# A change to a kernel

A Trainium2 kernel in raw Bass. Each change is traced through the code before it is run; then its result is given, and at the end why.

## The inputs

The reference program's inputs, by name, type and shape:

~~~text
x: float32 [4, 512, 512]
ctx_1024: float32 [4, 1601, 256]
pos_1xS: int32 [1, 512]
mask_BxS_ik0: int32 [4, 512]
L0_xattn_W_mem: float32 [512, 256]
L0_xattn_W_gate: float32 [512, 1024]
L0_xattn_b_gate: float32 [512]
L0_xattn_norm_w: float32 [512]
L1_xattn_ln_in_w: float32 [512]
L1_xattn_ln_post_attn_w: float32 [512]
L1_xattn_ln_post_cross_w: float32 [512]
L1_xattn_v_qkv: float32 [512, 1536]
L1_xattn_l_qkv: float32 [512, 1536]
L1_xattn_v_dense: float32 [512, 512]
L1_xattn_l_dense: float32 [512, 512]
L1_xattn_cq_w: float32 [512, 256]
L1_xattn_ckv_w: float32 [256, 512]
L1_xattn_cdense_w: float32 [256, 512]
L1_xattn_v_gate: float32 [512, 1376]
L1_xattn_v_up: float32 [512, 1376]
L1_xattn_v_down: float32 [1376, 512]
L1_xattn_l_gate: float32 [512, 1376]
L1_xattn_l_up: float32 [512, 1376]
L1_xattn_l_down: float32 [1376, 512]
~~~

## The kernel

This version passes the check below. Parts that the changes do not touch are left out, as marked.

~~~python
import concourse.bass as bass
from concourse import mybir
from contextlib import ExitStack
B, S, D = 4, 512, 512
KEYS, E = 1601, 256
P = 128
DT, ET, ST = D // P, E // P, S // P
KT = -(-KEYS // P)
KEY_TILES = [(i * P, min(P, KEYS - i * P)) for i in range(KT)]
KEY_BANKS = [(i * S, min(S, KEYS - i * S)) for i in range(-(-KEYS // S))]
KPAD = KEYS + KEYS % 2
NH, HD, CHD = 16, 32, 16
# ... lines 13 to 18 left out
def program(nc, t, out):
# ... lines 20 to 24 left out
    ones_d = scratch("ones_rows", [NH // 2, KPAD])
    k_heads_d = scratch("cross_k_by_part", [B, 2, ET * P, KPAD])
    q_heads_d = scratch("cross_q_by_part", [B, 2, ET * P, S])
    sums_d, shift_d = scratch("sums_by_head", [2, 4, S]), scratch("shift_by_head", [2, 4 * ST, P])
    inverse_d = scratch("inverse_sums", [2, P, NH // 4 * ST])
# ... lines 30 to 33 left out
    vs_d = scratch("self_v_by_group", [B, NH // 4, P, ST, P])
    att_d = scratch("self_rows_by_batch", [B, P, NH // 4, S])
# ... lines 36 to 38 left out
    with ExitStack() as keep:
        made = {}
        def sb(name, shape, dt=f32, ctx=keep):
            made[name] = made.get(name, 0) + 1
            return ctx.enter_context(nc.sbuf_tensor(f"{name}_{made[name]}" if made[name] > 1 else name, shape, dt))
# ... lines 44 to 63 left out
        def stage(names):
            ctx = ExitStack()
            sems = [ctx.enter_context(nc.semaphore(n)) for n in names.split()]
            return ctx, sems
        ctx, sems = stage("s_one s_const s_st s_pos s_hot s_tab s_w s_ms s_wm s_w12 s_w12c")
        s_one, s_const, s_st, s_pos, s_hot, s_tab, s_w, s_ms, s_wm, s_w12, s_w12c = sems
# ... lines 70 to 155 left out
        def split_w(dve, n, s_loaded, s_high, s_split, s_used, rows=P, width=512):
# ... lines 157 to 175 left out
        def memory_attention(b, early, cn, xh, xl, early_v):
            NB = len(KEY_BANKS)
            NU = DT + ET * NB
# ... lines 179 to 187 left out
            with ctx:
# ... lines 189 to 194 left out
                shift = sb("shift", [P, ST, P], f32r, ctx=ctx)
                pT = sb("pT", [P, 3, S], ctx=ctx)
                acc = sb("acc", [P, S], ctx=ctx)
                rq = sb("rq", [P, ST], ctx=ctx)
# ... lines 199 to 204 left out
                with nc.Block() as block:
# ... lines 206 to 220 left out
                    def _(act):
# ... lines 222 to 230 left out
                        for kt, (k0, kn) in enumerate(KEY_TILES):
                            act.wait_ge(s["s_sc"], kt + 1)
                            if kt >= 3:
                                act.wait_ge(s["s_pv"], kt - 2)
                                act.wait_ge(s["s_acc"], kt - 2)
                            nc.scalar.activation(pT[0:kn, kt % 3, :], ps[0:kn, 4 + kt % 3, :], ACT.Exp,
                                                 scale=float(D) ** -0.5).then_inc(s["s_exp"], 1)
                    @block.gpsimd
                    def _(pool):
                        for kt, (k0, kn) in enumerate(KEY_TILES):
                            pool.wait_ge(s["s_exp"], kt + 1)
# ... lines 242 to 248 left out
                    def _(dve):
# ... lines 250 to 261 left out
                        for q in range(ST):
# ... lines 263 to 267 left out
                            nc.vector.tensor_scalar(shift[:, q, :], neg_ident[:, :], row_max[:, q:q + 1], None,
                                                    ALU.mult).then_inc(s["s_dg"], 1)
# ... lines 270 to 273 left out
                        nc.vector.tensor_tensor(out=keep_expert[:, 1, 0:S - 1], in0=one[:, 0:S - 1], in1=one[:, 1:S],
                                                op=ALU.mult).then_inc(s["s_k"], 1)
# ... lines 276 to 284 left out
                        nc.vector.reciprocal(rq[:, :], ps[:, 7, 0:ST]).then_inc(s["s_cn"], 1)
# ... lines 286 to 302 left out
                    def _(pe):
                        for k in range(DT):
                            pe.wait_ge(s["s_ws"], k + 1)
                            pe.wait_ge(s["s_tl"], k + 1)
                            for e in range(ET):
                                cut = slice(e * P, (e + 1) * P)
# ... lines 309 to 326 left out
                        def scores(kt):
                            k0, kn = KEY_TILES[kt]
                            if kt >= 3:
                                pe.wait_ge(s["s_exp"], kt - 2)
# ... lines 331 to 336 left out
                            last.then_inc(s["s_sc"], 1)
# ... lines 338 to 340 left out
                        for kt, (k0, kn) in enumerate(KEY_TILES):
                            if kt + 2 < KT:
                                scores(kt + 2)
                            pe.wait_ge(s["s_exp"], kt + 1)
# ... lines 345 to 347 left out
                            last.then_inc(s["s_pv"], 1)
                        def gate_from_x(k):
                            pe.wait_ge(s["s_ws"], DT + k + 1)
                            for j in range(DT):
                                cut = slice(j * P, (j + 1) * P)
# ... lines 353 to 370 left out
        NORM_SEMS = "s_sq s_ss s_ln s_ex s_rs s_kp s_nh s_n s_nhi s_nlo "
        class Norm:
# ... lines 373 to 384 left out
            def sums(self, pe):
# ... lines 386 to 391 left out
            def roots(self, act):
                s = self.s
                for n in range(self.NS):
                    act.wait_ge(s["s_ss"], n + 1)
                    if n:
                        act.wait_ge(s["s_rs"], 2)
# ... lines 398 to 404 left out
            def apply(self, dve):
                s, rs, outs, full = self.s, self.rs, self.outs, self.full
                dve.wait_ge(s["s_ex"], 1)
                if self.NS == 2:
                    nc.vector.tensor_tensor(out=self.sums2[:, :], in0=rs[0], in1=rs[0], op=ALU.mult).then_inc(s["s_rs"], 1)
                    dve.wait_ge(s["s_ss"], 2)
                    dve.wait_ge(s["s_rs"], 1)
                    nc.vector.tensor_tensor(out=self.sums2[:, :], in0=self.sums2[:, :], in1=ps[:, self.bank + 1, :],
                                            op=ALU.mult).then_inc(s["s_rs"], 1)
                    for k in range(DT):
                        nc.vector.scalar_tensor_tensor(out=h[:, k, :], in0=h[:, k, :], scalar=cols[:, 0, k:k + 1],
                                                       in1=rs[0], op0=ALU.mult, op1=ALU.mult).then_inc(s["s_nh"], 1)
# ... lines 417 to 419 left out
                if len(outs) == 2:
                    for e in range(2):
                        nc.vector.tensor_tensor(out=self.kept[:, e, :], in0=rs[-1], in1=keep_expert[:, e, :],
                                                op=ALU.mult).then_inc(s["s_kp"], 1)
# ... lines 424 to 426 left out
                for n in range(len(tiles) + 1):
                    if n < len(tiles):
# ... lines 429 to 431 left out
                        nc.vector.scalar_tensor_tensor(out=full[:, n % 2, :], in0=h[:, k, :],
                                                       scalar=cols[:, self.w, k:k + 1], in1=by[e],
                                                       op0=ALU.mult, op1=ALU.mult).then_inc(s["s_n"], 1)
# ... lines 435 to 440 left out
        STACK = 3 * HD
        def gate_qkv(b, early, cn, early_v):
            names = ("s_c s_b s_eg s_g s_x s_xh s_xl s_sq s_sum s_ss s_rs s_tab s_h s_qf s_rot s_t1 s_rp s_rh s_rl s_rc s_rcc "
                     "s_vn s_up " + WSEMS)
# ... lines 445 to 453 left out
            with ctx:
# ... lines 455 to 465 left out
                with nc.Block() as block:
                    @block.sync
                    def _(sp):
                        for n in range(3 * G):
                            g, e, k = n // G, n % G // DT, n % DT
                            load_w(sp, n, weights[e][k * P:(k + 1) * P, g * D:(g + 1) * D], wl, s["s_ws"])
                            if n == RAW - 1:
                                sp.dma_start(keep_d[:, b, :].rearrange("e (a n) -> a e n", a=1), keep_expert[0:1, :, :])\
                                    .then_inc(s["s_up"], 16)
                                sp.dma_start(early_d[b], early_v[:, :]).then_inc(s["s_up"], 16)
                        sp.wait_ge(s["s_h"], DT)
                        sp.dma_start(gated_d[b], h[:, :, :]).then_inc(s["s_up"], 16)
                        for c in range(2 * DT):
                            dst, k = qs_d if c < DT else ks_d, c % DT
                            for part, rows, ready in ((0, hi, "s_rh"), (1, lo, "s_rl")):
                                sp.wait_ge(s[ready], c + 1)
                                sp.dma_start(dst[b, part, k * P:(k + 1) * P, :], rows[c].bitcast(f32)).then_inc(s["s_up"], 16)
                        sp.wait_ge(s["s_vn"], ST)
                        for g in range(NH // 4):
                            sp.dma_start(vs_d[b, g], v_nat[:, :, g * P:(g + 1) * P]).then_inc(s["s_up"], 16)
                        sp.wait_ge(s["s_up"], 16 * (3 + 4 * DT + NH // 4))
                    @block.scalar
                    def _(act):
# ... lines 489 to 503 left out
                        for n, (rs, src) in enumerate(((rs0, ps[:, bank[0], :]), (rs1, rs1[:, :]))):
# ... lines 505 to 508 left out
                            nc.scalar.activation(rs[:, :], src, ACT.Ln, bias=eps_col[:, 0:1], scale=1.0 / D).then_inc(s["s_rs"], 1)
                            act.wait_ge(s["s_rs"], 2 * n + 1)
                            nc.scalar.activation(rs[:, :], rs[:, :], ACT.Exp, scale=-0.5).then_inc(s["s_rs"], 1)
# ... lines 512 to 523 left out
                    def _(pool):
# ... lines 525 to 531 left out
                        for c in range(2 * DT):
# ... lines 533 to 537 left out
                            nc.gpsimd.tensor_tensor(out=t1[:, c % 2, :], in0=plain[:, c, :], in1=cos_r, op=ALU.mult)\
                                .then_inc(s["s_t1"], 1)
                    @block.vector
                    def _(dve):
# ... lines 542 to 548 left out
                        def fuse(j):
                            dve.wait_ge(s["s_eg"], j + 1)
                            dve.wait_ge(s["s_b"], j + 1)
                            nc.vector.tensor_tensor(out=eg[:, j, :], in0=eg[:, j, :], in1=ps[:, MC_BANKS[j], :], op=ALU.mult)\
# ... lines 553 to 556 left out
                        def mask_x(n):
# ... lines 558 to 562 left out
                            nc.vector.scalar_tensor_tensor(out=full[:, n % 2, :], in0=h[:, k, :], scalar=w_both[:, k:k + 1],
                                                           in1=keep_expert[:, e, :], op0=ALU.mult, op1=ALU.mult).then_inc(s["s_x"], 1)
# ... lines 565 to 569 left out
                        def second_sums():
                            dve.wait_ge(s["s_rs"], 2)
                            nc.vector.tensor_tensor(out=rs1[:, :], in0=rs0[:, :], in1=rs0[:, :], op=ALU.mult).then_inc(s["s_tab"], 1)
                            dve.wait_ge(s["s_ss"], 2)
                            dve.wait_ge(s["s_tab"], 1)
                            nc.vector.tensor_tensor(out=rs1[:, :], in0=rs1[:, :], in1=ps[:, bank[1], :], op=ALU.mult)\
                                .then_inc(s["s_tab"], 1)
                        def tables():
                            dve.wait_ge(s["s_rs"], 4)
                            nc.vector.tensor_tensor(out=rs1[:, :], in0=rs1[:, :], in1=rs0[:, :], op=ALU.mult).then_inc(s["s_tab"], 1)
                            dve.wait_ge(s["s_tab"], 3)
                            nc.vector.tensor_tensor(out=cos_r, in0=cos_t[:, :], in1=rs1[:, :], op=ALU.mult).then_inc(s["s_tab"], 1)
                            nc.vector.tensor_tensor(out=sin_r, in0=sin_t[:, :], in1=rs1[:, :], op=ALU.mult).then_inc(s["s_tab"], 1)
# ... lines 583 to 607 left out
                        for k in range(DT):
                            nc.vector.scalar_tensor_tensor(out=h[:, k, :], in0=h[:, k, :], scalar=cols[:, 0, k:k + 1],
                                                           in1=rs0[:, :], op0=ALU.mult, op1=ALU.mult).then_inc(s["s_h"], 1)
                        for n in range(2 * G, 2 * G + 2):
                            split(n)
                        for c in range(2 * DT + 1):
                            if c < 2 * DT:
# ... lines 615 to 617 left out
                                nc.vector.tensor_tensor(out=t2[:, c % 2, :], in0=ps[:, GATE_BANKS[c % 4], :], in1=sin_r,
                                                        op=ALU.mult).then_inc(s["s_rp"], 1)
# ... lines 620 to 632 left out
                    def _(pe):
                        for j in range(DT):
                            cut = slice(j * P, (j + 1) * P)
                            for k in range(ET):
                                last = three(ps[:, GATE_BANKS[j], :], w_hi[:, k, cut], w_lo[:, k, cut], cn_h[:, k, :], cn_l[:, k, :],
                                             False, k == ET - 1)
                            last.then_inc(s["s_c"], 1)
                        for j in range(DT):
                            cut = slice(j * P, (j + 1) * P)
                            for k in range(ET):
                                last = three(ps[:, MC_BANKS[j], :], w_hi[:, ET + k, cut], w_lo[:, ET + k, cut],
                                             cn_h[:, k, :], cn_l[:, k, :], k == 0, k == ET - 1)
                            last.then_inc(s["s_b"], 1)
                        def project(n, t0):
# ... lines 647 to 658 left out
                            wide = slice(t0 if e else 0, S)
                            for j in range(DT):
                                cut = slice(j * P, (j + 1) * P)
                                if g < 2:
                                    last = three(ps[:, bank[g * DT + j], wide], w_hi[:, n % SPLIT, cut], w_lo[:, n % SPLIT, cut],
                                                 xh_[:, k, wide], xl_[:, k, wide], first, end, skip_group_check=True)
                                elif (j + 1) * P > wide.start:
                                    last = three(ps[:, MC_BANKS[j], :], xh_[:, k, cut], xl_[:, k, cut],
                                                 w_hi[:, n % SPLIT, :], w_lo[:, n % SPLIT, :], first, end, skip_group_check=True)
                            last.then_inc(s["s_wu"], 1)
                        def rotate(c):
                            pe.wait_ge(s["s_qf"], c + 1)
                            if c == 0:
                                pe.wait_ge(s["s_rs"], 1)
# ... lines 673 to 678 left out
                        def run(t0):
                            for n in range(G + DT):
                                project(n, t0)
                            for n in range(2):
                                pe.wait_ge(s["s_sum"], (n + 1) * (DT - 1))
                                pe.wait_ge(s["s_qf"], n + 1)
                                nc.tensor.matmul(ps[:, bank[n], :], ones[:, :], sq[n][:, 0, :], start=True, stop=True)\
                                    .then_inc(s["s_ss"], 1)
                            for n in range(G + DT, 2 * G):
                                project(n, t0)
                            for c in range(DT):
                                rotate(c)
                            for n in range(2 * G, 2 * G + DT):
                                project(n, t0)
                                rotate(DT + n - 2 * G)
                            pe.wait_ge(s["s_rp"], 2 * DT + 1)
                            pe.wait_ge(s["s_tab"], 3)
                            for a in range(ST):
                                last = nc.tensor.matmul(ps[:, GATE_BANKS[0], a:a + 1], rs1[0:1, a * P:(a + 1) * P], ones[0:1, 0:1],
                                                        start=True, stop=True)
                            last.then_inc(s["s_rc"], 1)
                            for n in range(2 * G + DT, 3 * G):
                                project(n, t0)
                        for_v_tokens(early_v, run)
                clear(sems)
        def self_side_work(groups, steps, maxima, lead):
            feed = [("max", 0, i) for i in range(maxima)] + [("turn", 0)]
            for g in range(1, groups):
                units = [("max", g, i) for i in range(maxima)]
                feed += units[:2] + [("turn", g - 1)] * (g > 1) + units[2:]
            feed.append(("turn", groups - 1))
            first = maxima + 1 + lead
# ... lines 711 to 728 stand in the diff
            GB, SCALE = NH // 4, float(HD) ** -0.5
            NG = B * GB
            max_units = [(0, 0, 4), (1, 0, 2), (1, 2, 2)] + [(q, j, 1) for q in (2, 3) for j in range(4)]
            score_units = [(kt, j, 1) for kt in (0, 1) for j in range(4)] + [(2, 0, 2), (2, 2, 2), (3, 0, 4)]
            NU = len(score_units)
            ends = {i: kt for i, (kt, j, n) in enumerate(score_units) if j + n == 4}
            start, by_step = self_side_work(NG, NU, len(max_units), 8)
            order = start + [o for now in by_step for o in now]
            banked = [o for o in order if o[0] in ("max", "turn")]
            place = {o: n for n, o in enumerate(banked)}
            VALUES, SUMS, SCORES = 3, 4, 5
            with ctx:
                k_r, q_r = sb("k_ring", [P, RING * 4, S], f32r, ctx=ctx), sb("q_ring", [P, RING * 4, S], f32r, ctx=ctx)
                v_r = sb("v_ring", [P, RING, ST, P], ctx=ctx)
                row_max = sb("row_max_s", [P, 2, 4, ST], ctx=ctx)
# ... lines 744 to 759 stand in the diff
                            for ring, src, parts in ((q_r, qs_d, (0, 0, 1)), (k_r, ks_d, (0, 1, 0))):
# ... lines 761 to 813 stand in the diff
                            act.wait_ge(s["s_pv"], ST * (g + 1))
                            if g >= 2:
                                act.wait_ge(s["s_at"], g - 1)
                            nc.scalar.activation(osb[:, g % 2, :, :], ps[:, VALUES:SUMS + 1, :], ACT.Copy).then_inc(s["s_ob"], 1)
                        for v in range(NG * NU):
                            g, i = divmod(v, NU)
                            kt, j, n = score_units[i]
                            u, width = g * ST + kt, S - kt * P
                            act.wait_ge(s["s_sc"], v + 1)
                            if u >= 3 and j == 0:
                                act.wait_ge(s["s_pv"], u - 2)
                            nc.scalar.activation(pT[:, u % 3, j:j + n, 0:width], heads_of(ps[:, SCORES + v % 3, :], n, width),
                                                 ACT.Exp, scale=SCALE).then_inc(s["s_exp"], 1)
                            if g and i == 2:
                                keep_sums(g - 1)
                        keep_sums(NG - 1)
                    @block.vector
                    def _(dve):
# ... lines 832 to 841 stand in the diff
                                if o[0] == "turn" and g >= 2:
                                    dve.wait_ge(s["s_so"], 16 * (g - 1))
                                dve.wait_ge(s["s_fill"], n + 1)
                                if o[0] == "max":
                                    q, j, heads = max_units[o[2]]
                                    nc.vector.tensor_reduce(out=row_max[:, g % 2, j:j + heads, q],
                                                            in_=heads_of(bank, heads, (q + 1) * P), axis=AX.X, op=ALU.max)\
# ... lines 849 to 854 stand in the diff
                            if o not in place:
                                return
                            n, g = place[o], o[1]
                            bank = ps[:, n % 3, :]
                            if n >= 3:
                                pe.wait_ge(s["s_used"], n - 2)
                            if o[0] == "max":
                                q, j, heads = max_units[o[2]]
                                width, cut, at = (q + 1) * P, slice(q * P, (q + 1) * P), 4 * (g % RING) + j
                                if o[2] == 0:
                                    pe.wait_ge(s_kq[g % RING], 16 * KQ_LOADS * (g // RING + 1))
                                nc.tensor.matmul(heads_of(bank, heads, width)[:, :, cut], ident_b[:, :], mask_qk[:, 0:heads, :],
                                                 start=True, stop=False, skip_group_check=True)
                                for m in range(heads):
                                    last = nc.tensor.matmul(bank[:, m * width:(m + 1) * width], q_r[0:STACK, at + m, cut],
                                                            k_r[0:STACK, at + m, 0:width], start=False, stop=m == heads - 1,
                                                            skip_group_check=True)
                            else:
                                pe.wait_ge(s["s_used"], place["max", g, len(max_units) - 1] + 1)
                                last = nc.tensor.matmul(bank[0:4 * ST, 0:P],
                                                        row_max[:, g % 2, :, :].rearrange("p j q -> p (j q)"), neg_ident[:, :],
                                                        start=True, stop=True)
                            last.then_inc(s["s_fill"], 1)
                        def scores(v):
                            g, i = divmod(v, NU)
                            kt, j, heads = score_units[i]
                            width, cut, at = S - kt * P, slice(kt * P, (kt + 1) * P), 4 * (g % RING) + j
                            bank = ps[:, SCORES + v % 3, :]
                            if v == 0:
                                pe.wait_ge(s["s_one"], 16)
                            if i == 0:
                                pe.wait_ge(s["s_sh"], 16 * (g + 1))
                            if v >= 3:
                                pe.wait_ge(s["s_exp"], v - 2)
                            nc.tensor.matmul(heads_of(bank, heads, width)[:, :, 0:P], ident_b[:, :], mask_kq[:, 0:heads, :],
                                             start=True, stop=False, skip_group_check=True)
                            for m in range(heads):
                                last = nc.tensor.matmul(bank[:, m * width:(m + 1) * width], k_r[0:STACK + 1, at + m, cut],
                                                        q_r[0:STACK + 1, at + m, kt * P:S], start=False, stop=m == heads - 1,
                                                        skip_group_check=True)
                            last.then_inc(s["s_sc"], 1)
                        def values(v):
# ... lines 897 to 901 left out
                            pe.wait_ge(s["s_exp"], v + 1)
                            if kt == 0:
                                pe.wait_ge(s_vr[g % RING], 16 * (g // RING + 1))
                                if g:
                                    pe.wait_ge(s["s_ob"], g)
                            for m in range(4):
                                nc.tensor.matmul(ps[m * HD:(m + 1) * HD, VALUES, kt * P:S],
                                                 v_r[:, g % RING, kt, m * HD:(m + 1) * HD], pT[:, u % 3, m, 0:width],
                                                 start=kt == 0, stop=kt == ST - 1)
                            for m in range(4):
                                last = nc.tensor.matmul(ps[m * HD:(m + 1) * HD, SUMS, kt * P:S], ones[:, 0:HD],
                                                        pT[:, u % 3, m, 0:width], start=kt == 0, stop=kt == ST - 1)
                            last.then_inc(s["s_pv"], 1)
# ... lines 915 to 918 left out
                        for v in range(NG * NU):
                            todo = [o for o in by_step[v] if o in place]
# ... lines 921 to 930 left out
        def add_projection(b, tiles, early_v):
# ... lines 932 to 936 left out
            with ctx:
                att, own = sb("att_in", [P, DT, S], ctx=ctx), sb("own", [P, 2, 2, S], ctx=ctx)
                ah, al = (sb(f"att_{n}", [P, 2, DT, S], f32r, ctx=ctx) for n in ("h", "l"))
                with nc.Block() as block:
                    @block.sync
                    def _(sp):
                        for k in range(DT):
                            sp.dma_start(att[:, k, :], att_d[b, :, k, :]).then_inc(s["s_att"], 16)
                            if k == 0:
                                for e in range(2):
                                    sp.dma_start(keep_expert[:, e, :], keep_d[e, b].rearrange("(o n) -> o n", o=1).broadcast_to((P, S)))\
# ... lines 948 to 968 left out
                    def _(dve):
                        def mask_rows(n):
# ... lines 971 to 975 left out
                            nc.vector.tensor_tensor(out=own[:, k % 2, e, :], in0=att[:, k, :], in1=keep_expert[:, e, :],
                                                    op=ALU.mult).then_inc(s["s_own"], 1)
# ... lines 978 to 985 left out
                    def _(pe):
                        def run(t0):
                            for n in range(NW):
                                k, e = divmod(n, 2)
                                wide = slice(t0 if e else 0, S)
                                pe.wait_ge(s["s_ws"], n + 1)
                                pe.wait_ge(s["s_low"], n + 1)
                                for j in range(DT):
                                    cut = slice(j * P, (j + 1) * P)
                                    last = three(ps[:, j, wide], w_hi[:, n % SPLIT, cut], w_lo[:, n % SPLIT, cut],
# ... lines 996 to 1001 left out
        def cross_projections(b):
            names = "s_c s_th s_tl s_k s_h s_l s_v s_vc s_q s_qh s_ql s_up s_ms " + NORM_SEMS + WSEMS
# ... lines 1004 to 1006 left out
            NB, RING = len(KEY_BANKS), 7
# ... lines 1008 to 1011 left out
            with ctx:
# ... lines 1013 to 1019 left out
                with nc.Block() as block:
                    @block.sync
                    def _(sp):
# ... lines 1023 to 1028 left out
                        sp.dma_start(h_d[b], h[:, :, :]).then_inc(s["s_up"], 16)
                        sp.wait_ge(s["s_vc"], KT)
                        for g in range(NH // 4):
                            sp.dma_start(v_heads_d[b, g], v_aug[:, :, 4 * g:4 * g + 4, :]).then_inc(s["s_up"], 16)
                        for o, i in made[KT:]:
                            if o == "k":
                                c, (k0, kn) = i // NB, KEY_BANKS[i % NB]
                                kn += kn % 2
                                for part, src, ready in ((0, hi, "s_h"), (1, lo, "s_l")):
                                    sp.wait_ge(s[ready], i + 1)
                                    sp.dma_start(k_heads_d[b, part, c * P:(c + 1) * P, k0:k0 + kn],
                                                 src[:, c, k0:k0 + kn].bitcast(f32)).then_inc(s["s_up"], 16)
                            else:
                                for part, src, ready in ((0, q_hi, "s_qh"), (1, q_lo, "s_ql")):
                                    sp.wait_ge(s[ready], i + 1)
                                    sp.dma_start(q_heads_d[b, part, i * P:(i + 1) * P, :], src[:, i, :].bitcast(f32))\
                                        .then_inc(s["s_up"], 16)
                        sp.wait_ge(s["s_up"], 16 * (1 + NH // 4 + 2 * ET * NB + 2 * ET))
# ... lines 1047 to 1105 left out
                    def _(pe):
# ... lines 1107 to 1110 left out
                        norm2.sums(pe)
                        pe.wait_ge(s["s_ws"], ET)
                        pe.wait_ge(s["s_tl"], len(units))
                        for n, (o, i) in enumerate(made):
# ... lines 1115 to 1121 left out
                            elif o == "k":
                                c, (k0, kn) = i // NB, KEY_BANKS[i % NB]
                                kn += kn % 2
                                cut = slice(c * P, (c + 1) * P)
                                for e in range(ET):
                                    last = three(ps[:, bank[o, i], 0:kn], w_hi[:, e, cut], w_lo[:, e, cut],
                                                 ch[:, e, k0:k0 + kn], cl[:, e, k0:k0 + kn], e == 0, e == ET - 1)
                                last.then_inc(s["s_k"], 1)
                            else:
# ... lines 1131 to 1133 left out
                                for k in range(DT):
                                    cut = slice(k % 2 * E + i * P, k % 2 * E + (i + 1) * P)
                                    last = three(ps[:, bank[o, i], :], w_hi[:, ET + k // 2, cut], w_lo[:, ET + k // 2, cut],
# ... lines 1137 to 1139 left out
        def cross_side_work(groups, steps, maxima, lead):
            feed = [("max", 0, i) for i in range(maxima)] + [("turn", 0)]
            for g in range(1, groups):
                units = [("max", g, i) for i in range(maxima)]
                feed += units[:2] + [("turn", g - 1)] * (g > 1) + units[2:]
            feed.append(("turn", groups - 1))
            first = maxima + 1 + lead
            start, feed, given, by_step = feed[:first], feed[first:], 0, []
            for u in range(groups * steps):
                g, kt = divmod(u, steps)
                now = []
                if g and kt == 7:
                    now.append(("flip", g - 1))
                due = -(-(u + 1) * (maxima + 1) // steps)
                while feed and given < due:
                    now.append(feed.pop(0))
                    given += 1
                by_step.append(now)
            early = [("dense", b, j) for b in range(groups // 4 - 1) for j in range(4)]
            by_step.append([("flip", groups - 1)] + early + [("dense", groups // 4 - 1, j) for j in range(4)])
            return start, by_step
        def cross_attention(h_all):
            RING, KQ_LOADS = 3, 12
            names = ("s_zero s_kq0 s_kq1 s_kq2 s_v0 s_v1 s_v2 s_one s_cw s_ch s_cl s_hin s_fill s_used s_rm s_sh s_sc s_exp "
                     "s_pv s_ob s_rs s_rq s_so s_ro s_rb s_at s_ac s_high s_low")
            ctx, sems = stage(names)
            s = dict(zip(names.split(), sems))
            s_kq, s_vr = ([s[f"{n}{i}"] for i in range(RING)] for n in ("s_kq", "s_v"))
            GB, SCALE = NH // 4, float(CHD) ** -0.5
            NG = B * GB
            PAIRS, QUARTERS = 2, len(MAX_STARTS)
            UNITS = PAIRS * ST * QUARTERS
            start, by_step = cross_side_work(NG, KT, UNITS, 12)
            order = start + [o for now in by_step for o in now]
            banked = [o for o in order if o[0] in ("max", "turn", "dense")]
            place = {o: n for n, o in enumerate(banked)}
            with ctx:
                k_r = sb("kx_ring", [P, RING, 2, KPAD], f32r, ctx=ctx)
                q_r = sb("qx_ring", [P, RING, 2, S], f32r, ctx=ctx)
                v_r = sb("vx_ring", [P, RING, KT, 4, CHD + 1], ctx=ctx)
# ... lines 1180 to 1182 left out
                shift = sb("shift_x", [4 * ST, 2, P], ctx=ctx, dt=f32r)
                pT = sb("pT_x", [P, 3, 4, S], ctx=ctx)
                osb, att = sb("osb_x", [P, 2, S], ctx=ctx), sb("att_x", [P, S], ctx=ctx)
                sums, rq = sb("sums_x", [P, 4 * ST], ctx=ctx), sb("rq_x", [P, 4 * ST], ctx=ctx)
                rq_rows = sb("rq_rows", [P, S], ctx=ctx)
                pairs = sb("att_pairs", [P, 2, S], ctx=ctx)
                ah, al = sb("cross_h", [P, NG // 2, S], f32r, ctx=ctx), sb("cross_l", [P, NG // 2, S], f32r, ctx=ctx)
                with nc.Block() as block:
                    @block.sync
                    def _(sp):
                        def load_keys(g):
                            b, i, r0 = g // GB, g % RING, g % GB * 4 * CHD
                            if g >= RING:
                                sp.wait_ge(s["s_sc"], 4 * KT * (g - RING + 1))
                            else:
                                sp.wait_ge(s["s_zero"], 2 * (g + 1))
                            for ring, src in ((q_r, q_heads_d), (k_r, k_heads_d)):
                                for par in range(2):
                                    for r in range(3):
                                        rows = slice(par * STEP + r * CHD, par * STEP + (r + 1) * CHD)
                                        part = src[b, (r // 2 if ring is q_r else r % 2), r0:r0 + 4 * CHD, :]
                                        heads = part.rearrange("(a two r) n -> two r a n", two=2, r=CHD)
                                        sp.dma_start(ring[rows, i, :, :].bitcast(f32), heads[par]).then_inc(s_kq[i], 16)
                        def load_values(g):
                            if g >= RING:
                                sp.wait_ge(s["s_pv"], KT * (g - RING + 1))
                            sp.dma_start(v_r[:, g % RING, :, :, :], v_heads_d[g // GB, g % GB]).then_inc(s_vr[g % RING], 16)
# ... lines 1210 to 1215 left out
                        for par in range(2):
                            row = par * STEP + SHIFT
                            sp.dma_start(k_r[row:row + 1, :, :, :].bitcast(f32).rearrange("o i a n -> o (i a) n"),
                                         ones_d[0:2 * RING].rearrange("(o h) n -> o h n", o=1)).then_inc(s["s_one"], 16)
# ... lines 1220 to 1226 left out
                        sp.wait_ge(s["s_hin"], 16 * B * DT)
                    @block.gpsimd
                    def _(pool):
                        def shifts(g):
                            pool.wait_ge(s["s_used"], place["turn", g] + 1)
                            pool.dma_start(shift_d[g % 2], shift[:, g % 2, :].bitcast(f32)).then_inc(s["s_so"], 16)
                            pool.wait_ge(s["s_so"], 16 * (g + 1))
                            heads = shift_d[g % 2].rearrange("(a two q) n -> two a (q n)", two=2, q=ST)
                            pool.dma_start(q_r[SHIFT:P:STEP, g % RING, :, :].bitcast(f32), heads).then_inc(s["s_sh"], 16)
                        def scale_rows(g):
                            pool.wait_ge(s["s_ob"], g + 1)
                            if g:
                                pool.wait_ge(s["s_rq"], g)
                            pool.dma_start(sums_d[g % 2], osb[CHD:P:HD, g % 2, :]).then_inc(s["s_ro"], 16)
                            pool.wait_ge(s["s_ro"], 16 * (2 * g + 1))
                            pool.dma_start(sums[:, :], sums_d[g % 2].rearrange("j (c n) -> (j c) n", n=4 * ST)).then_inc(s["s_rs"], 16)
                            pool.wait_ge(s["s_rq"], g + 1)
                            pool.dma_start(inverse_d[g % 2], rq[:, :]).then_inc(s["s_ro"], 16)
                            pool.wait_ge(s["s_ro"], 16 * (2 * g + 2))
                            if g:
                                pool.wait_ge(s["s_at"], g)
                            for j in range(4):
                                pool.dma_start(rq_rows[j * HD:(j + 1) * HD, :],
                                               inverse_d[g % 2, j * HD:(j + 1) * HD, :].rearrange("(o c) n -> o (c n)", o=1)
                                               .broadcast_to((HD, S))).then_inc(s["s_rb"], 16)
                        def pack(g):
                            pool.wait_ge(s["s_rb"], 64 * (g + 1))
                            if g:
                                pool.wait_ge(s["s_ac"], 64 * g)
                            nc.gpsimd.tensor_tensor(out=att[:, :], in0=osb[:, g % 2, :], in1=rq_rows[:, :], op=ALU.mult)\
                                .then_inc(s["s_at"], 1)
                            pool.wait_ge(s["s_at"], g + 1)
# ... lines 1259 to 1282 left out
                    def _(act):
                        def keep_sums(g):
                            act.wait_ge(s["s_pv"], KT * (g + 1))
                            if g >= 2:
                                act.wait_ge(s["s_at"], g - 1)
                            nc.scalar.activation(osb[:, g % 2, :], ps[:, 4, :], ACT.Copy).then_inc(s["s_ob"], 1)
# ... lines 1289 to 1294 left out
                        for u in range(NG * KT):
                            g, kt = divmod(u, KT)
                            kn = KEY_TILES[kt][1]
                            for j in range(4):
                                v = 4 * u + j
                                act.wait_ge(s["s_sc"], v + 1)
                                if u >= 3 and j == 0:
                                    act.wait_ge(s["s_pv"], u - 2)
                                nc.scalar.activation(pT[0:kn, u % 3, j, :], ps[0:kn, 5 + v % 3, :], ACT.Exp, scale=SCALE)\
                                    .then_inc(s["s_exp"], 1)
# ... lines 1305 to 1311 left out
                    def _(dve):
                        for i in range(RING):
                            nc.vector.memset(q_r[:, i, :, :].bitcast(f32), 0.0).then_inc(s["s_zero"], 1)
                            nc.vector.memset(k_r[:, i, :, :].bitcast(f32), 0.0).then_inc(s["s_zero"], 1)
                        for o in order:
# ... lines 1317 to 1322 left out
                            if o[0] == "flip":
                                g = o[1]
                                dve.wait_ge(s["s_rs"], 16 * (g + 1))
                                if g:
                                    dve.wait_ge(s["s_ro"], 32 * g)
                                nc.vector.reciprocal(rq[:, :], sums[:, :]).then_inc(s["s_rq"], 1)
                            else:
                                n, g = place[o], o[1]
                                at = 2 * (n % 2)
                                if o[0] == "turn" and g >= 2:
                                    dve.wait_ge(s["s_so"], 16 * (g - 1))
                                dve.wait_ge(s["s_fill"], n + 1)
                                if o[0] == "max":
                                    pair, quarter, q = o[2] % PAIRS, o[2] // PAIRS % QUARTERS, o[2] // (PAIRS * QUARTERS)
                                    nc.vector.tensor_reduce(out=quarters[:, g % 2, pair, :, q, quarter],
                                                            in_=ps[:, at:at + 2, 0:MAXW], axis=AX.X, op=ALU.max)\
                                        .then_inc(s["s_used"], 1)
                                elif o[0] == "turn":
                                    nc.vector.tensor_copy(shift[:, g % 2, :], ps[0:4 * ST, at, 0:P]).then_inc(s["s_used"], 1)
# ... lines 1342 to 1435 left out
        def feed_forward(expert, groups, h_all, x_hi, x_lo, keep_all, flags=None):
# ... lines 1437 to 1441 left out
            NC, NG = len(HID_TILES), len(groups)
# ... lines 1443 to 1450 left out
            place = {o: n for n, o in enumerate(tiles)}
# ... lines 1452 to 1455 left out
            with ctx:
# ... lines 1457 to 1461 left out
                with nc.Block() as block:
# ... lines 1463 to 1603 left out
                    def _(pe):
# ... lines 1605 to 1609 left out
                        for n, (w, c) in enumerate(tiles):
# ... lines 1611 to 1618 left out
                            if w == "d":
# ... lines 1620 to 1625 left out
                                for j in range(DT):
                                    cut = slice(j * P, (j + 1) * P)
                                    last = three(ps[:, j, :], w_hi[0:cn, slot, cut], w_lo[0:cn, slot, cut],
                                                 hi[0:cn, c % 2, :], lo[0:cn, c % 2, :], c % NC == 0, c % NC == NC - 1)
                            else:
# ... lines 1631 to 1637 left out
                                for k in range(DT):
                                    cut = slice(k * cn, (k + 1) * cn)
# ... lines 1640 to 1645 left out
        with nc.Fori(0, B) as b:
            with ExitStack() as front:
                early = front.enter_context(nc.sbuf_tensor("early", [P, 2 * DT, S], f32, side="right"))
                cn = front.enter_context(nc.sbuf_tensor("cn", [P, DT, S], f32r, side="right"))
# ... lines 1650 to 1712 left out
~~~

## The check

Each version is built for the chip and then run in the instruction-level simulator with its race detector on. The run must end, and the outputs must be finite and agree with the reference within bounds. A version can fail by a data race, a semaphore race, a deadlock, NaN or inf, wrong values, a read of memory that it has not written, or a refusal by the build. The simulator fills memory that was never written with NaN and refuses most reads of bytes that still belong to an earlier tile.

## Change 1, to the kernel above

~~~diff
--- before.py
+++ after.py
@@ -711,18 +711,18 @@
             start, feed, given, by_step = feed[:first], feed[first:], 0, []
             for v in range(groups * steps):
                 g, i = divmod(v, steps)
-                now = [("flip", g - 1)] if g and i == 8 else []
+                now = [("flip", g - 1, i - 4)] if g and 4 <= i < 8 else []
                 due = -(-(v + 1) * (maxima + 1) // steps)
                 while feed and given < due:
                     now.append(feed.pop(0))
                     given += 1
                 by_step.append(now)
-            by_step.append([("flip", groups - 1)])
+            by_step.append([])
             return start, by_step
         def self_attention():
             RING, KQ_LOADS = 4, 6
-            names = ("s_kq0 s_kq1 s_kq2 s_kq3 s_v0 s_v1 s_v2 s_v3 s_one s_fill s_used s_so s_sh s_sc s_exp s_pv s_ob s_ro s_rs "
-                     "s_rq s_rb s_at s_up")
+            names = ("s_kq0 s_kq1 s_kq2 s_kq3 s_v0 s_v1 s_v2 s_v3 s_one s_fill s_used s_so s_sh s_sc s_exp s_pv s_ob "
+                     "s_rq s_at s_up s_last")
             ctx, sems = stage(names)
             s = dict(zip(names.split(), sems))
             s_kq, s_vr = ([s[f"{n}{i}"] for i in range(RING)] for n in ("s_kq", "s_v"))
@@ -744,16 +744,13 @@
                 shift = sb("shift_s", [4 * ST, 2, P], f32r, ctx=ctx)
                 pT = sb("pT_s", [P, 3, 4, S], ctx=ctx)
                 osb, att = sb("osb_s", [P, 2, 2, S], ctx=ctx), sb("att_s", [P, 2, S], ctx=ctx)
-                sums, rq = sb("sums_s", [P, 4 * ST], ctx=ctx), sb("rq_s", [P, 4 * ST], ctx=ctx)
                 rq_rows = sb("rq_rows_s", [P, S], ctx=ctx)
                 def heads_of(bank, n, width):
                     return bank[:, 0:n * width].rearrange("p (j k) -> p j k", j=n)
                 with nc.Block() as block:
                     @block.sync
                     def _(sp):
-                        sp.dma_start(k_r[STACK:STACK + 1, :, :].bitcast(f32).rearrange("a (r h) n -> a r (h n)", r=8),
-                                     ones_d[:, 0:RING * 4 // 8 * S].rearrange("(a r) n -> a r n", a=1)).then_inc(s["s_one"], 16)
-                        for g in range(NG):
+                        def load_keys(g):
                             b, i, rows = g // GB, g % RING, slice(g % GB * P, (g % GB + 1) * P)
                             if g >= RING:
                                 sp.wait_ge(s["s_sc"], NU * (g - RING + 1))
@@ -761,53 +758,46 @@
                                 for r, part in enumerate(parts):
                                     sp.dma_start(ring[r * HD:(r + 1) * HD, 4 * i:4 * i + 4, :].bitcast(f32),
                                                  src[b, part, rows, :].rearrange("(j d) n -> d j n", d=HD)).then_inc(s_kq[i], 16)
+                        def load_values(g):
                             if g >= RING:
                                 sp.wait_ge(s["s_pv"], ST * (g - RING + 1))
-                            sp.dma_start(v_r[:, i, :, :], vs_d[b, g % GB]).then_inc(s_vr[i], 16)
+                            sp.dma_start(v_r[:, g % RING, :, :], vs_d[g // GB, g % GB]).then_inc(s_vr[g % RING], 16)
+                        def shifts(g):
+                            sp.wait_ge(s["s_used"], place["turn", g] + 1)
+                            sp.dma_start(shift_d[g % 2], shift[:, g % 2, :].bitcast(f32)).then_inc(s["s_so"], 16)
+                            sp.wait_ge(s["s_so"], 16 * (g + 1))
+                            i = g % RING
+                            sp.dma_start(q_r[STACK:STACK + 1, 4 * i:4 * i + 4, :].bitcast(f32),
+                                         shift_d[g % 2].rearrange("(o j q) n -> o j (q n)", o=1, q=ST)).then_inc(s["s_sh"], 16)
+                        load_keys(0)
+                        load_keys(1)
+                        sp.dma_start(k_r[STACK:STACK + 1, :, :].bitcast(f32).rearrange("a (r h) n -> a r (h n)", r=8),
+                                     ones_d[:, 0:RING * 4 // 8 * S].rearrange("(a r) n -> a r n", a=1)).then_inc(s["s_one"], 16)
+                        load_values(0)
+                        shifts(0)
+                        load_values(1)
+                        load_keys(2)
+                        load_values(2)
+                        for g in range(1, NG):
+                            if g + 2 < NG:
+                                load_keys(g + 2)
+                                load_values(g + 2)
+                            shifts(g)
+                        sp.wait_ge(s["s_last"], 2)
+                        sp.dma_start(att_d[B - 1, :, GB - 1, :], att[:, (NG - 1) % 2, :]).then_inc(s["s_up"], 16)
+                        sp.wait_ge(s["s_up"], 16 * NG)
                     @block.gpsimd
                     def _(pool):
-                        def shifts(g):
-                            pool.wait_ge(s["s_used"], place["turn", g] + 1)
-                            pool.dma_start(shift_d[g % 2], shift[:, g % 2, :].bitcast(f32)).then_inc(s["s_so"], 16)
-                            pool.wait_ge(s["s_so"], 16 * (g + 1))
-                            i = g % RING
-                            pool.dma_start(q_r[STACK:STACK + 1, 4 * i:4 * i + 4, :].bitcast(f32),
-                                           shift_d[g % 2].rearrange("(o j q) n -> o j (q n)", o=1, q=ST)).then_inc(s["s_sh"], 16)
-                        def spread_sums(g):
-                            pool.wait_ge(s["s_ob"], g + 1)
-                            pool.dma_start(sums_d[g % 2], osb[0:P:HD, g % 2, 1, :]).then_inc(s["s_ro"], 16)
-                            pool.wait_ge(s["s_ro"], 16 * (2 * g + 1))
-                            if g:
-                                pool.wait_ge(s["s_rq"], g)
-                            pool.dma_start(sums[:, :], sums_d[g % 2].rearrange("j (c n) -> (j c) n", n=4 * ST)).then_inc(s["s_rs"], 16)
                         def scale_rows(g):
-                            pool.wait_ge(s["s_rq"], g + 1)
-                            pool.dma_start(inverse_d[g % 2], rq[:, :]).then_inc(s["s_ro"], 16)
-                            pool.wait_ge(s["s_ro"], 16 * (2 * g + 2))
-                            if g:
-                                pool.wait_ge(s["s_at"], g)
-                            for j in range(4):
-                                pool.dma_start(rq_rows[j * HD:(j + 1) * HD, :],
-                                               inverse_d[g % 2, j * HD:(j + 1) * HD, :].rearrange("(o c) n -> o (c n)", o=1)
-                                               .broadcast_to((HD, S))).then_inc(s["s_rb"], 16)
-                            pool.wait_ge(s["s_rb"], 64 * (g + 1))
+                            pool.wait_ge(s["s_rq"], ST * (g + 1))
                             if g >= 2:
                                 pool.wait_ge(s["s_up"], 16 * (g - 1))
                             nc.gpsimd.tensor_tensor(out=att[:, g % 2, :], in0=osb[:, g % 2, 0, :], in1=rq_rows[:, :], op=ALU.mult)\
                                 .then_inc(s["s_at"], 1)
                             pool.wait_ge(s["s_at"], g + 1)
                             pool.dma_start(att_d[g // GB, :, g % GB, :], att[:, g % 2, :]).then_inc(s["s_up"], 16)
-                        shifts(0)
-                        for g in range(NG):
-                            if g:
-                                spread_sums(g - 1)
-                            if g + 1 < NG:
-                                shifts(g + 1)
-                            if g:
-                                scale_rows(g - 1)
-                        spread_sums(NG - 1)
-                        scale_rows(NG - 1)
-                        pool.wait_ge(s["s_up"], 16 * NG)
+                        for g in range(NG - 1):
+                            scale_rows(g)
                     @block.scalar
                     def _(act):
                         def keep_sums(g):
@@ -832,10 +822,11 @@
                         for o in order:
                             g = o[1]
                             if o[0] == "flip":
-                                dve.wait_ge(s["s_rs"], 16 * (g + 1))
+                                cut = slice(o[2] * P, (o[2] + 1) * P)
+                                dve.wait_ge(s["s_ob"], g + 1)
                                 if g:
-                                    dve.wait_ge(s["s_ro"], 32 * g)
-                                nc.vector.reciprocal(rq[:, :], sums[:, :]).then_inc(s["s_rq"], 1)
+                                    dve.wait_ge(s["s_at"], g)
+                                nc.vector.reciprocal(rq_rows[:, cut], osb[:, g % 2, 1, cut]).then_inc(s["s_rq"], 1)
                             else:
                                 n = place[o]
                                 bank = ps[:, n % 3, :]
@@ -849,6 +840,14 @@
                                         .then_inc(s["s_used"], 1)
                                 else:
                                     nc.vector.tensor_copy(shift[:, g % 2, :], bank[0:4 * ST, 0:P]).then_inc(s["s_used"], 1)
+                        g = NG - 1
+                        dve.wait_ge(s["s_ob"], NG)
+                        dve.wait_ge(s["s_at"], g)
+                        nc.vector.reciprocal(rq_rows[:, :], osb[:, g % 2, 1, :]).then_inc(s["s_last"], 1)
+                        dve.wait_ge(s["s_last"], 1)
+                        dve.wait_ge(s["s_up"], 16 * (g - 1))
+                        nc.vector.tensor_tensor(out=att[:, g % 2, :], in0=osb[:, g % 2, 0, :], in1=rq_rows[:, :], op=ALU.mult)\
+                            .then_inc(s["s_last"], 1)
                     @block.tensor
                     def _(pe):
                         def fill(o):
~~~

### Trace

1. Hunks in order.
   - `self_side_work`: one flip at `i == 8` becomes four flips at `i` 4..7, and the trailing flip becomes an empty step.
   - Names: `s_ro`, `s_rs` and `s_rb` go, `s_last` comes.
   - Buffers: `sums` and `rq` go.
   - SP: loads become functions, shifts move from Pool to SP, and SP stores the last group.
   - Pool: keeps only the multiply and store for g = 0..14.
   - DVE: reciprocal of `osb[:, g % 2, 1, cut]` into `rq_rows[:, cut]`, plus an epilogue for g = 15.

2. Contents of the new reciprocal input. The SUMS matmuls use `ones[:, 0:HD]` as stationary operand and write partitions `m * HD:(m + 1) * HD` for m = 0..3. Every one of the 128 partitions therefore holds its head's sum. At kt = 0 the columns are 0:512 with start set, and later tiles add to kt*128:512. `keep_sums` copies banks 3 and 4 into `osb[:, g % 2, :, :]`, so index 1 holds the sums, already broadcast. The removed DRAM route produced the same values. Input and output are fp32 SBUF [128, 128], both from partition 0, legal on VectorE.

3. Flip counts. Here NG = 16, NU = 11 and ST = 4. Group 1 steps 4..7 carry ("flip", 0, 0..3), and group 15 carries flips of 14. Thus `s_rq` ends at 4*15 = 60. Pool waits 4 at g = 0, 32 at g = 7 and 60 at g = 14. Flips are not in `banked`, so `place` and all `s_used` thresholds stay unchanged. PE filters with `o in place`.

4. Reuse of the single `rq_rows`. Can flip g overwrite it while Pool multiplies g-1? The flip waits `s_at` >= g, which counts multiplies 0..g-1. Pool reads only after all four flips. Both directions are ordered.

5. Reuse of `osb`. `keep_sums(g)` for g >= 2 waits `s_at` >= g-1, so multiply g-2 is finished, and that multiply itself waited for flips g-2. The new DVE reads are covered by this chain. For g = 15 the threshold is 14, and Pool reaches 15.

6. Does moving the flip earlier lock DVE? At step 11g+4 DVE waits `s_ob` >= g. ACT reaches `keep_sums(g-1)` after the exp of step 11g+2, needing `s_pv` >= 4g. The scores through 11g+2 and values of group g-1 depend on fills from steps before 11g+4, and DVE serves those before the flip. Values of group g at kt = 0 wait for `s_ob` g, which ACT supplies without DVE's flip. The `s_at` wait at g-1 needs Pool's g-2, whose flips lie one group earlier. No cycle appears in the printed lines; the PE loop body is left out.

7. SP order against the feed. Start has 11+1+8 = 20 items: max 0 (11), turn 0, max 1 units 0..7. It needs keys 0 and 1, both issued before `shifts(0)`. Then come max 1 units 8..10, max 2 units 0,1, turn 1: the sixth item, due at v = 4. Keys 2 are issued before iteration 1, so `shifts(1)` is reachable. In general turn g needs max g+1 units 0,1, whose keys iteration g-1 issued.

8. Can SP stall on ring waits? Iteration g issues keys g+2 after `s_sc` >= 11(g-1) and values after `s_pv` >= 4(g-1), covering groups through g-2. Neither needs shift g. At g = 7 the thresholds are 66 and 24, met before group 7's scores. At g = 13 keys 15 wait 132; at 14 and 15 only shifts remain. Turn 15 is item 172 after start, issued at v = 156 in group 14, before group 15 begins at 165. This closes the deadlock question for SP.

9. Shift row counts. Could `s_sh` >= 16(g+1) be met by DMA g+1? Turn g+1 is filled at about 11g+4, after PE passed the `s_sh` wait for group g at scores 11g. SP needs turn g+1's `s_used` before the next shift DMA, so only DMAs 0..g can have incremented. The same chain orders the reuse of `shift_d[g % 2]` by `shifts(g+2)` after row DMA g. `s_so` is drained each time, so DVE's threshold 16(g-1) is exact.

10. Row overwrites. `q_r[96]` of slot g%4 was last read by scores of group g-4, which precede turn g in PE order; the Trainium skill's TensorE page says matmuls complete in program order. The ones DMA touches only `k_r` partition 96, while `load_keys` writes 0..95 and the max matmuls read `0:STACK`. `s_one` is awaited at v = 0, before the first read of row 96.

11. DVE epilogue. `s_ob` >= 16 means osb slot 1 is written, `s_at` >= 15 means Pool finished with `rq_rows`. The reciprocal raises `s_last` to 1, and the multiply waits for it, so the same-engine read-after-write has a semaphore. SP waits 2 before storing.

12. Att slot 1 was last read by store 13. DVE waits `s_up` >= 16*14 = 224. Store 14 may already be issued, so could its increments stand in for store 13's? The Trainium skill's DMA page warns that two DMAs in flight on one semaphore can fill the count early. Strictly on hardware this is loose. The retained Pool wait has the identical mix: before multiply 14 it waits 208 with stores 12 and 13 possibly open, on the same Pool queue. The check accepted that form, and SP's own increment cannot help because it waits behind `s_last`. A residual risk stays here, since the waiter is now another engine.

13. `s_up` end. Fifteen Pool stores plus one SP store give 256, and SP waits 16*16 = 256, the full total; no subset meets it. Both queues feed one semaphore only at this point. Pool's removed final wait is thereby replaced before `clear`. The last store goes to `att_d[3, :, 3, :]`, matching group 15, from slot 15 % 2 = 1.

14. Removed waits. `s_rs`, `s_ro` and `s_rb` ordered only deleted buffers and DRAM hops. No printed self-attention line still names them. SBUF use shrinks.

15. Weighing. Data flow, ring waits and counts all close. The riskiest new access is DVE's write of `att[:, 1, :]` against store 13, closed by `dve.wait_ge(s["s_up"], 16 * (g - 1))` to the standard the earlier version met. The forecast is a pass, with a semaphore race the main alternative.

Verdict before the run: it passes the check (chance of passing: 84 in 100).

### Result

The version failed with a semaphore race.

~~~text
SemaphoreRace: Pool (I-2306) waits for semaphore $185 s_up >= 16, which can be met by Pool (I-2299) (incremented it to 16) and also by Pool (I-2303) (incremented it to 32): on hardware the wait may pass after either.
~~~

## Trying a fix

Step 12 saw this mix but let it pass. In `scale_rows(2)` Pool (I-2306) waits for `s_up` >= 16, meaning store 0, likely I-2299. Store 1, likely I-2303, is already issued, and nothing orders its increment after store 0's or after the wait. Its 16 engine increments can fill the count before store 0 has finished reading `att[:, 0, :]`. Before the change, Pool issued further DMAs between stores and waited on `s_ro` and `s_rb`; the removal of that traffic set the fault off. DVE's wait for 224 has the same slip against store 14. A repair must issue store g only after stores 0..g-1 have landed. Waiting there, not before the multiply, covers both waiters and keeps two slots.

~~~diff
--- before.py
+++ after.py
@@ -791,9 +791,9 @@
                         def scale_rows(g):
                             pool.wait_ge(s["s_rq"], ST * (g + 1))
-                            if g >= 2:
-                                pool.wait_ge(s["s_up"], 16 * (g - 1))
                             nc.gpsimd.tensor_tensor(out=att[:, g % 2, :], in0=osb[:, g % 2, 0, :], in1=rq_rows[:, :], op=ALU.mult)\
                                 .then_inc(s["s_at"], 1)
                             pool.wait_ge(s["s_at"], g + 1)
+                            if g:
+                                pool.wait_ge(s["s_up"], 16 * g)
                             pool.dma_start(att_d[g // GB, :, g % GB, :], att[:, g % 2, :]).then_inc(s["s_up"], 16)
                         for g in range(NG - 1):
~~~

At Pool's wait for 16*g only stores 0..g-1 have been issued, so no increment is surplus. Multiply g reuses the slot of store g-2, covered by the wait before store g-1. Store 14 follows Pool's wait for 224, so DVE's 224 is safe; SP's store follows DVE's wait, and 256 counts everything. No cycle or space is added. The main remaining risk is a fault hidden in the moved SP traffic or in left-out lines. Chance of passing: 87 in 100.

The patched version failed with a semaphore race.

~~~text
SemaphoreRace: SP (I-2292) increments semaphore 185:s_up from 240 to 256 and is not ordered after Pool (I-5326)'s wait for it >= 240, which can be met by Pool (I-2369) (incremented it to 240) and also by this update: on hardware the wait may pass after either.
~~~

### A second try, on top of the first

The first fault is gone: the message no longer concerns stores 0 and 1. A second one, which it hid, now shows. Store 14 by Pool (I-2369) brings `s_up` to 240, and SP's last store (I-2292) adds 16, to 256. Pool (I-5326) waits for 240; no printed line asks Pool for that, so the wait likely belongs to left-out or generated closing code that collects Pool's 15 stores. SP waits only for `s_last`, so its store is ordered neither after that wait nor after store 14, and its increments can stand in for missing ones. The change's SP store on `s_up` set this off. Each queue needs its own count. `s_so` is already raised by SP alone and stands at a drained 256 after `shifts(NG - 1)`.

~~~diff
--- before.py
+++ after.py
@@ -785,6 +785,7 @@
                             shifts(g)
                         sp.wait_ge(s["s_last"], 2)
-                        sp.dma_start(att_d[B - 1, :, GB - 1, :], att[:, (NG - 1) % 2, :]).then_inc(s["s_up"], 16)
-                        sp.wait_ge(s["s_up"], 16 * NG)
+                        sp.dma_start(att_d[B - 1, :, GB - 1, :], att[:, (NG - 1) % 2, :]).then_inc(s["s_so"], 16)
+                        sp.wait_ge(s["s_so"], 16 * (NG + 1))
+                        sp.wait_ge(s["s_up"], 16 * (NG - 1))
                     @block.gpsimd
                     def _(pool):
~~~

`s_up` now counts only Pool's stores and ends at 240, so no SP increment can meet Pool's wait. `s_so` goes from a drained 256 to 272, and DVE's largest wait on it, 224, is counted before that. SP still waits for both queues before the block closes. No cycle, semaphore or space is added. The remaining risk is another hidden fault in later or left-out code. Chance of passing: 86 in 100.

The patched version passed the check.

The pass bears out both repairs together; it was not run on a chip. They cure the races by ordering Pool's stores and keeping SP's store off `s_up`. Two Pool stores can no longer be open at once. "A repair must issue store g only after stores 0..g-1 have landed" is too strong: a semaphore for each slot of `att` would let two stores be open safely. The first try's "only stores 0..g-1 have been issued" leaves out SP's store, which could already be issued at Pool's wait for 224; that was safe because it follows DVE's wait for the same count. Where Pool's wait for 240 comes from remains a guess at left-out or generated code.

## Why change 1 failed

A threshold proves its counted stores complete only if each further increment is ordered after them or after the wait. The Trainium skill's DMA page says that each engine's increment lands after its earlier writes. In the passing kernel, `spread_sums(1)` issued a Pool DMA after store 0 and waited `s_ro` >= 48 before store 1.

The second fault falls under the same rule, across queues: SP's increment must follow Pool's wait or the stores it counts.

A chip can be harmed: multiply 2 may overwrite `att[:, 0, :]` while store 0 still reads it. This was not run on a chip. Whether the second fault can harm one cannot be told from the printed lines: SP itself waits for 256 at the end of its block, and the lines around Pool's wait for 240 are not printed.

The trace in hindsight. Step 12 raised the right question, then dismissed it: "The retained Pool wait has the identical mix" and "The check accepted that form". The line was the same but its surroundings were not. The step assumed that stores 12 and 13 could both be open in the old kernel, without looking at what Pool waited for between them.

Step 14 is false for the same reason: "ordered only deleted buffers and DRAM hops" overlooks that these waits also drained the earlier `s_up` store.

Step 12's DVE case is a real fault of the same kind: 224 can be met with store 13 open while store 14 adds increments. In the patched version store 14 is issued only after Pool's own wait for 224. Step 15's "counts all close" and "to the standard the earlier version met" fall with it.

Step 13's total of 256 is sound for SP's own wait, but it does not make the shared semaphore safe. The step looked only at that wait. The second run shows a Pool wait for 240 that SP's store could also meet.

To carry over. When waits on other DMAs are removed from a queue, check whether they also kept two stores on a shared semaphore from being open together; a retained wait line must be recounted in its new surroundings. When a store moves to another queue, give it another semaphore, as the second try did.
